# A change to a kernel

A Trainium2 kernel in raw Bass. Each change is traced through the code before it is run; then its result is given, and at the end why.

## The inputs

From the reference program:

~~~python
kernel_name = 'mk_vit_tower_d2_tok_img512_r4_66d335'
~~~

The reference program's inputs, by name, type and shape:

~~~text
x: float32 [8, 32, 32, 29]
L0_tok_W: float32 [29, 128]
L0_attn_Wq: float32 [128, 128]
L0_attn_bq: float32 [128]
L0_attn_Wk: float32 [128, 128]
L0_attn_bk: float32 [128]
L0_attn_Wv: float32 [128, 128]
L0_attn_bv: float32 [128]
L0_attn_Wo: float32 [128, 128]
L0_attn_bo: float32 [128]
L0_attn_gamma: float32 [128]
L0_attn_beta: float32 [128]
L0_ffn_attn_w: float32 [128, 1]
L0_ffn_attn_b: float32 [1]
L0_ffn_gate_w: float32 [128, 8]
L0_ffn_gate_b: float32 [8]
L0_ffn_w1: float32 [8, 128, 512]
L0_ffn_b1: float32 [8, 512]
L0_ffn_w2: float32 [8, 512, 128]
L0_ffn_b2: float32 [8, 128]
L1_attn_W_qkv: float32 [128, 384]
L1_attn_b_qkv: float32 [384]
L1_attn_W_proj: float32 [128, 128]
L1_attn_b_proj: float32 [128]
L1_ffn_Wr: float32 [128, 8]
L1_ffn_W1: float32 [8, 128, 512]
L1_ffn_b1: float32 [8, 512]
L1_ffn_W2: float32 [8, 512, 128]
L1_ffn_b2: float32 [8, 128]
~~~

## The kernel

This version passes the check below. Parts that the changes do not touch are left out, as marked.

~~~python
from contextlib import ExitStack
import concourse.bass as bass
from concourse import mybir
F32 = mybir.dt.float32
F32R = mybir.dt.float32r
BF16 = mybir.dt.bfloat16
I32 = mybir.dt.int32
U32 = mybir.dt.uint32
ALU = mybir.AluOpType
ACT = mybir.ActivationFunctionType
AX = mybir.AxisListType.X
P = 128
EPS = 1e-5
CH = 512
TPC = CH // P
ROW = P + 2
LIMIT = 60.0
class Tally:
    def __init__(self, start, parity=0):
        self.start, self.count, self.parity = start, 0, parity
    def next(self):
        self.count += 1
        return self.start + self.count
    def buffer(self):
        return (self.parity + self.count + 1) % 2
    def ends(self, count):
        assert self.count == count, (self.count, count)
class Core:
    def __init__(self, nc, ctx, tag):
        self.nc, self.ctx, self.tag = nc, ctx, tag
    def sb(self, name, shape, dt=F32):
        return self.ctx.enter_context(self.nc.sbuf_tensor(f"{self.tag}_{name}", shape, dt))
    def ps(self, name, shape):
        return self.ctx.enter_context(self.nc.psum_tensor(f"{self.tag}_{name}", shape, F32))
    def sem(self, name):
        return self.ctx.enter_context(self.nc.semaphore(f"{self.tag}_{name}"))
def split_f32r(nc, eng, hi, lo, src):
    nc.vector.tensor_copy(hi, src)
    eng.drain()
# ... lines 40 to 44 left out
def normalise(nc, dve, src, dst, stat, mv, veps, rs, var_done, rs_done, n, tiles=TPC):
# ... lines 46 to 51 left out
    nc.vector.tensor_scalar(veps[:, :], mv[:, :, 1], EPS, None, ALU.add).then_inc(var_done, 1)
    dve.wait_ge(rs_done, n)
    for i in range(tiles):
        last = nc.vector.tensor_scalar(dst(i), src(i), mv[:, i, 0:1], rs[:, i:i + 1], ALU.subtract, ALU.mult)
    return last
def moments(nc, dve, src, stat, mv, veps, var_done, tiles=TPC):
    for i in range(tiles):
        nc.vector.bn_stats(stat[:, i, :], src(i))
    dve.drain()
    for i in range(tiles):
        nc.vector.bn_aggr(mv[:, i, :], stat[:, i, :])
    dve.drain()
    nc.vector.tensor_scalar(veps[:, :], mv[:, :, 1], EPS, None, ALU.add).then_inc(var_done, 1)
def standardise(nc, src, dst, mv, rs, tiles=TPC):
# ... lines 66 to 71 stand in the diff
    KT = NH
    F = ins["xT"].shape[0]
    CPB = S // CH
    SCALE = float(DH) ** -0.5
# ... lines 76 to 82 stand in the diff
    UPP = 2 * KT
    BPP = UPP // 2
    assert T == NH == 8 and DH == 16 and CPB == 2
# ... lines 86 to 102 stand in the diff
        ks = [c.sb(f"ks{p}", [P, KT, HP * P], F32R) for p in range(2)]
        v = [c.sb(f"v{p}", [P, T, KT, 32]) for p in range(2)]
        n0 = [c.sb(f"n0{p}", [P, T, D]) for p in range(2)]
        xt = [c.sb(f"xt{p}", [F, S]) for p in range(2)]
# ... lines 107 to 121 left out
        most2, bound2, unsafe = c.sb("most2", [1, 2]), c.sb("bound2", [1, 1]), c.sb("unsafe", [1, 1], I32)
        parts = [c.sb(f"parts{p}", [D, 2, 2, HALF], F32R) for p in range(2)]
        stat_e, mv_e, veps_e, rs_e = c.sb("stat_e", [P, TPC, 6]), c.sb("mv_e", [P, TPC, 2]), c.sb("veps_e", [P, TPC]), c.sb("rs_e", [P, TPC])
        stat_f, mv_f, veps_f, rs_f = c.sb("stat_f", [P, TPC, 6]), c.sb("mv_f", [P, TPC, 2]), c.sb("veps_f", [P, TPC]), c.sb("rs_f", [P, TPC])
# ... lines 126 to 168 stand in the diff
        @block.sync
# ... lines 170 to 191 stand in the diff
            for i, n in enumerate(("Wq", "Wk", "Wv", "Wo")):
                sp.dma_start(w_raw[:, i, :], ins[n]).then_inc(w_in, 16)
            for i, n in enumerate(("bq", "bk")):
                sp.dma_start(bcol[:, i:i + 1], ins[n].rearrange("(d o) -> d o", o=1)).then_inc(w_in, 16)
            sp.dma_start(pieces_f[:, :], ins["pieces"]).then_inc(w_in, 16)
            for i, n in enumerate(("bv", "bo", "gamma", "beta", "attn_w")):
                sp.dma_start(brow[:, i, :], ins[n].rearrange("(o d) -> o d", o=1).broadcast_to([P, D])).then_inc(w_in, 16)
# ... lines 199 to 209 stand in the diff
                pool.wait_ge(var_e, b * CPB + (ch + 1))
                nc.gpsimd.tensor_tensor(rs_e[:, :], veps_e[:, :], half[:, 0:TPC], ALU.pow).then_inc(root_e, 1)
            def root_finish(b, half_, second):
                pool.wait_ge(var_f, b * 4 + (half_ * 2 + second + 1))
                nc.gpsimd.tensor_tensor(rs_f[:, :], veps_f[:, :], half[:, 0:TPC], ALU.pow).then_inc(root_f, 1)
            def embed_step(kind, ch, b):
                if kind == "E":
                    root_embed(b, ch)
                elif kind in ("q", "k"):
                    i = "qk".index(kind)
                    pool.wait_ge((qf_done, kf_done)[i], b * CPB + (ch + 1))
                    nc.gpsimd.tensor_tensor(sq[i][ch][:, :], qf[i][ch][:, :], qf[i][ch][:, :], ALU.mult).then_inc(sq_done, 1)
            def stream(b, half_):
                rows = [brow[:, i:i + 1, :].broadcast_to([P, TPC, D]) for i in (2, 3)]
                r = res[half_][:, :, :]
                tiles = bass.ds(b * T + half_ * TPC, TPC)
                pool.wait_ge(normal_done, b * 2 + (half_ + 1))
                nc.gpsimd.tensor_tensor(r, r, rows[0], ALU.mult)
                pool.drain()
                nc.gpsimd.tensor_tensor(r, r, rows[1], ALU.add)
                pool.drain()
                nc.gpsimd.tensor_tensor(H[:, tiles, :], H[:, tiles, :], r, ALU.add).then_inc(stream_done, 1)
            def finish(part, b, half_):
                if part == "add_bias":
                    root_finish(b, half_, 0)
                elif part == "normal":
                    stream(b, half_)
                elif part == "moments":
                    root_finish(b, half_, 1)
            def batch(b, par, prior, more):
                for m in range(BURSTS):
# ... lines 241 to 253 stand in the diff
                pool.drain()
                pool.sem_inc(cleared, 2)
# ... lines 256 to 266 stand in the diff
                for u in range(UNITS):
                    act.wait_ge(qk_done, b * UNITS + (u + 1))
                    act.wait_ge(pv_done, b * UNITS + (u + 1))
                    nc.scalar.activation(probs[u % NPR][:, :], psS[score_buffer(u)][:, :, :].rearrange("p a n -> p (a n)"),
                                         ACT.Exp).then_inc(exp_done, 1)
            act.sem_inc(kparts_out, 16)
            act.wait_ge(cleared, 2)
            for ch in range(CPB):
                redistribute(act, 0, 0, 1, ch)
            rounds(batch)
        @block.tensor
        def _(pe):
            def embed_step(kind, ch, b, par, ps):
                n = b * CPB + (ch + 1)
                if kind == "E":
                    pe.wait_ge(x_in[par], (b + (2 - par)) * 8)
# ... lines 283 to 285 left out
                    last.then_inc(emb_ps, 1)
# ... lines 287 to 291 left out
                elif kind in ("q", "k"):
                    pe.wait_ge(nt_done, n)
                    hi, lo, done = (wq_hi, wq_lo, q_ps) if kind == "q" else (wk_hi, wk_lo, k_ps)
                    product(nc, ps, hi[:, :], lo[:, :], nT_hi[ch][:, :], nT_lo[ch][:, :]).then_inc(done, 1)
# ... lines 296 to 305 left out
                    last.then_inc(v_ps, 1)
            def keys(b, par, h, kt, rows):
                hp, p = divmod(h, 2)
                return ks[par][64 * p:64 * p + rows, kt, hp * P:(hp + 1) * P]
# ... lines 310 to 316 stand in the diff
                        hp, p = divmod(h, 2)
                        rows, cols = slice(64 * p, 64 * p + KQ), slice(hp * P, (hp + 1) * P)
                        pe.wait_ge(pre_max, j * T + (b * (T * KT) + h + 1))
                        for a in range(2):
                            last = nc.tensor.matmul(psS[FREE[h % 2]][:, a, :], stage[rows, cols], ks[par][rows, 4 * a:4 * a + 4, cols],
                                                    start=True, stop=True)
                        last.then_inc(pre_qk, 1)
                pe.wait_ge(pre_max, (b + 1) * (T * KT) + 2)
                if read:
                    pe.wait_ge(psA_free, read)
                nc.tensor.transpose(psA[:, 0:P], negmax[:, :, :, :].rearrange("p q j h -> p (q j h)"), ident[:, :]).then_inc(gt_ps, 1)
                pe.wait_ge(gparts_done, b + 1)
            def rescue(b, par, read):
                pe.wait_ge(unsafe_done, b + 1)
                pe.sem_inc(waited, 1)
                with pe.If(pe.value_load(unsafe[0:1, 0:1], min_val=0, max_val=1)):
                    maximum(b, par, read)
# ... lines 334 to 342 stand in the diff
                    last = nc.tensor.matmul(psS[score_buffer(u)][:, p, :], ks[par][64 * p:64 * p + KG, kt, hp * P:(hp + 1) * P],
                                            queries(par, hp, p, a), start=True, stop=True)
                last.then_inc(qk_done, 1)
            def weigh(b, par, u):
                hp, rest = divmod(u, UPP)
                a, kt = divmod(rest, KT)
                if rest == 0:
                    pe.wait_ge(o_evac, b * HP + (hp + 1))
                for g in range(4):
                    p, cc = divmod(g, 2)
                    cols = p * CH + cc * HALF
# ... lines 354 to 371 stand in the diff
            def batch(b, par, prior, more):
                uses = psA_uses(b, prior)
                for m in range(BURSTS):
                    pe.wait_ge(exp_done, b * UNITS + (2 * m + 2))
                    if more and m == RESCUE:
                        rescue(b + 1, 1 - par, uses.next())
                        uses.count -= 1
# ... lines 379 to 394 stand in the diff
                if (kind, ch) == ("T", 0):
                    pe.wait_ge(wsplit, 1)
                if (kind, ch) == ("v", 0):
                    rescue(0, 0, 0)
                embed_step(kind, ch, 0, 0, FIRST_PS[kind, ch])
            pe.wait_ge(cleared, 2)
            for u in range(3):
# ... lines 402 to 411 stand in the diff
            dve.sem_inc(pre_qk, 1)
            dve.sem_inc(pre_max, 2)
            nc.vector.memset(worst[:, :, :], 0.0)
            nc.vector.memset(negmax[:, :, :, :], 0.0)
            def embed_read(kind, ch, b, par, ps, free):
                n = b * CPB + (ch + 1)
                dve.drain()
                if kind == "E":
                    dve.wait_ge(emb_ps, n)
                    read = nc.vector.tensor_tensor(H[:, bass.ds(b * T + ch * TPC, TPC), :], ps.rearrange("p (i d) -> p i d", d=D),
                                                   pe_tab[:, ch * TPC:(ch + 1) * TPC, :], ALU.add)
                elif kind == "T":
# ... lines 424 to 432 left out
                else:
                    dve.wait_ge(v_ps, n)
                    if b < 2 and ch == 0:
                        dve.wait_ge(cleared, (2, 4)[b])
                    read = nc.vector.tensor_tensor(v[par][:, ch * TPC:(ch + 1) * TPC, :, 0:DH], ps.rearrange("p (i j d) -> p i j d", j=KT, d=DH),
                                                   brow[:, 0:1, :].rearrange("p o (j d) -> p o j d", d=DH).broadcast_to([P, TPC, KT, DH]),
                                                   ALU.add)
                if free:
                    read.then_inc(psA_free, 1)
            def embed_rest(kind, ch, b, par):
                n = b * CPB + (ch + 1)
                if kind == "E":
                    dve.drain()
                    moments(nc, dve, lambda i: H[:, bass.ds(b * T + (ch * TPC + i), 1), :], stat_e, mv_e, veps_e, var_e)
                elif kind == "T":
                    dve.drain()
                    nc.vector.tensor_copy(nT_hi[ch][:, :], nT[ch][:, :])
                    dve.drain()
# ... lines 451 to 457 stand in the diff
                    nc.vector.tensor_copy(hi, src).then_inc((qf_done, kf_done)[i], 1)
                    dve.drain()
                    nc.vector.tensor_tensor(lo, src, hi.bitcast(F32), ALU.subtract).then_inc((qparts_done, kparts_done)[i], 1)
                elif kind == "N" and ch == CPB - 1:
# ... lines 462 to 476 left out
            def finish(part, b, half_):
                rows = [brow[:, i:i + 1, :].broadcast_to([P, TPC, D]) for i in range(5)]
                r = res[half_]
                tiles = bass.ds(b * T + half_ * TPC, TPC)
                dve.drain()
                if part == "add_bias":
                    nc.vector.tensor_tensor(r[:, :, :], r[:, :, :], rows[1], ALU.add)
                    dve.drain()
                    moments(nc, dve, lambda i: r[:, i, :], stat_f, mv_f, veps_f, var_f)
                elif part == "normal":
                    dve.wait_ge(root_f, b * 4 + (half_ * 2 + 1))
                    standardise(nc, lambda i: r[:, i, :], lambda i: r[:, i, :], mv_f, rs_f).then_inc(normal_done, 1)
                elif part == "moments":
                    dve.wait_ge(stream_done, b * 2 + (half_ + 1))
                    moments(nc, dve, lambda i: H[:, bass.ds(b * T + (half_ * TPC + i), 1), :], stat_f, mv_f, veps_f, var_f)
                    nc.vector.tensor_copy(mean1[:, tiles], mv_f[:, :, 0])
                elif part == "second":
                    dve.wait_ge(root_f, b * 4 + (half_ * 2 + 2))
                    standardise(nc, lambda i: H[:, bass.ds(b * T + (half_ * TPC + i), 1), :], lambda i: r[:, i:i + 1, :], mv_f, rs_f)
                    nc.vector.tensor_copy(rstd1[:, tiles], rs_f[:, :])
                elif part == "score":
                    nc.vector.tensor_tensor(r[:, :, :], r[:, :, :], rows[4], ALU.mult)
# ... lines 499 to 505 stand in the diff
                    for p in range(2):
                        rows = slice(64 * p, 64 * p + KQ)
                        nc.vector.tensor_copy(stage[rows, :].unsqueeze(1), qs[b % 2][rows, bass.ds(j, 1), :]).then_inc(staged, 1)
                    for h in range(T):
                        dve.wait_ge(pre_qk, j * T + (b * (T * KT) + h + 2))
                        dve.sem_inc(waited, 1)
                        nc.vector.tensor_reduce(negmax[:, h % 2, bass.ds(j, 1), h // 2], psS[FREE[h % 2]][:, :, :].rearrange("p a n -> p (a n)"),
                                                AX, ALU.max, negate=True).then_inc(pre_max, 1)
                dve.wait_ge(gt_ps, b + 1)
                nc.vector.tensor_copy(gf[:, :], psA[0:64, 0:P])
                dve.drain()
                nc.vector.tensor_copy(gparts[:, 0, :], gf[:, :])
                dve.drain()
                nc.vector.tensor_tensor(gparts[:, 1, :], gf[:, :], gparts[:, 0, :].bitcast(F32), ALU.subtract)
            def no_maximum():
                dve.sem_inc(pre_max, T * KT)
                dve.sem_inc(gt_ps, 1)
                dve.sem_inc(pre_qk, T * KT)
                dve.sem_inc(staged, 2 * KT)
                nc.vector.memset(gparts[:, :, :].bitcast(F32), 0.0)
# ... lines 526 to 532 stand in the diff
                    maximum(b)
                with dve.Else():
                    no_maximum()
                dve.drain()
# ... lines 537 to 557 stand in the diff
                nc.vector.tensor_tensor(res[t // TPC][:, t % TPC:t % TPC + 2, :], psA[:, 0:2 * P].rearrange("p (q d) -> p q d", q=2),
                                        n0[par][:, t:t + 2, :], ALU.add).then_inc(psA_free, 1)
            def batch(b, par, prior, more):
                for m in range(BURSTS):
                    q, r = divmod(m, BPP)
                    if r == BPP - 1:
# ... lines 564 to 585 stand in the diff
            embed_read("E", 0, 0, 0, FIRST_PS["E", 0], False)
            embed_rest("E", 0, 0, 0)
            embed_read("E", 1, 0, 0, FIRST_PS["E", 1], False)
# ... lines 589 to 596 left out
            dve.sem_inc(wsplit, 1)
# ... lines 598 to 602 left out
                embed_rest(kind, ch, 0, 0)
            dve.drain()
            dve.sem_inc(psA_free, 1)
# ... lines 606 to 615 stand in the diff
    nc.vector.tensor_tensor(more, theirs, mine, ALU.is_gt)
    nc.vector.tensor_tensor(same, theirs, mine, ALU.is_equal)
    dve.drain()
    nc.vector.tensor_tensor(same, same, lower.unsqueeze(1).broadcast_to(shape), ALU.mult)
    dve.drain()
    nc.vector.tensor_tensor(more, more, same, ALU.add)
    dve.drain()
    return nc.vector.tensor_reduce(out, more, AX, ALU.add)
# ... lines 624 to 645 left out
def expert_items(nc, c, block, items, ident, rows, raw1, raw2, rawb1, rawb2, out_func, rows_wait, rows_next, weigh,
# ... lines 647 to 660 left out
    hi_done, x_done, h_ps, g_done, lo_done, y_ps, y_done, t_read = (c.sem(n) for n in "hi_done x_done h_ps g_done lo_done y_ps y_done t_read".split())
# ... lines 662 to 665 left out
        def hidden(it, k, then=None):
# ... lines 667 to 697 left out
    def _(pe):
# ... lines 699 to 714 left out
        def second(it, k, n):
# ... lines 716 to 740 left out
        pe.sem_inc(y_ps, 2)
        pe.sem_inc(t_ps, 2)
# ... lines 743 to 750 left out
    def _(dve):
        def split_x(it, k):
            j, b = items.x_of(it, k), xb(it, k)
            dve.wait_ge(hi_done, j + 1)
            nc.vector.tensor_tensor(x_lo[b][:, :], psX[:, :], x_hi[b][:, :].bitcast(F32), ALU.subtract).then_inc(x_done, 1)
# ... lines 756 to 766 left out
        def low(it, k, n):
            m, i = it * R + k, k % 2
            dve.wait_ge(g_done, m * NB + (n + 1 + NB))
            nc.vector.tensor_tensor(g_lo[i][:, n, :], g[:, n, :], g_hi[i][:, n, :].bitcast(F32), ALU.subtract).then_inc(lo_done, 1)
        def body(it, k, does):
# ... lines 772 to 774 left out
            for n in range(NB):
                if does(1):
                    low(*items.at(it, k, 1), n)
                due, step, ahead = others[n]
                if due:
                    step(*items.at(it, k, ahead))
        dve.sem_inc(g_done, NB)
        dve.sem_inc(lo_done, NB)
        dve.sem_inc(y_done, 2)
        dve.sem_inc(t_read, 1)
# ... lines 785 to 797 left out
def sequence_gates(nc, H, mean1, rstd1, score1, gate, chosen, ins, B, S, D):
    E = ins["w1"].shape[0]
    T = S // P
    NT = B * T
    K = 2
    assert E == B == 8
    with ExitStack() as ctx:
# ... lines 805 to 809 left out
        spread = c.sb("spread", [P, NT, B])
# ... lines 811 to 823 left out
        tab_in, mx_done, pool_done, exp_done, gate_out, gate_in, pe_gate, dve_gate = (c.sem(n) for n in (
# ... lines 825 to 827 left out
        def _(sp):
            for dst, n in ((own[:, :, :], "own"), (lower[:, :, :], "lower"), (places[:, :, :, :], "places")):
                sp.dma_start(dst, ins[n]).then_inc(tab_in, 16)
            sp.dma_start(attn_b[:, :], ins["attn_b"].rearrange("(o d) -> o d", o=1).broadcast_to([P, 1])).then_inc(tab_in, 16)
            sp.dma_start(gate_w[:, :], ins["gate_w"]).then_inc(tab_in, 16)
            sp.dma_start(gate_b[:, :], ins["gate_b"].rearrange("(o d) -> o d", o=1).broadcast_to([B, E])).then_inc(tab_in, 16)
            sp.dma_start(ident_b[:, :], ins["ident"][0:B, 0:B]).then_inc(tab_in, 16)
# ... lines 835 to 838 left out
            sp.dma_start(gate[:, :, :], d_gate.rearrange("(o b) k -> o b k", o=1).broadcast_to([P, B, K])).then_inc(gate_in, 16)
# ... lines 840 to 846 left out
        def _(act):
            act.wait_ge(dve_gate, 1)
            nc.scalar.activation(e_sc[:, :, :], sc[:, :, :], ACT.Exp).then_inc(exp_done, 1)
            act.wait_ge(dve_gate, 6)
            nc.scalar.activation(pr[:, 0, :], lg[:, :], ACT.Exp, bias=nmx[:, :]).then_inc(exp_done, 1)
# ... lines 852 to 864 left out
        def _(dve):
# ... lines 866 to 871 left out
            nc.vector.tensor_tensor(sc[:, :, :], sc[:, :, :], mx_all[:, :].unsqueeze(2).broadcast_to([P, B, T]), ALU.subtract).then_inc(dve_gate, 1)
            dve.wait_ge(exp_done, 1)
            nc.vector.tensor_reduce(zs[:, :], e_sc[:, :, :], AX, ALU.add).then_inc(dve_gate, 1)
# ... lines 875 to 884 left out
            nc.vector.tensor_tensor(spread[:, :, :], own[:, :, :], e_sc[:, :, :].rearrange("p b t -> p (b t)").unsqueeze(2).broadcast_to([P, NT, B]),
                                    ALU.mult).then_inc(dve_gate, 1)
# ... lines 887 to 894 left out
            dve.wait_ge(exp_done, 2)
# ... lines 896 to 919 left out
            nc.vector.tensor_scalar(g2[:, :], g2[:, :], rsm[:, :], None, ALU.mult).then_inc(dve_gate, 1)
def sequence_experts(nc, H, ident, mean1, rstd1, gate, chosen, ins, B, S, D):
    E, _, HID = ins["w1"].shape
    NB = HID // P
    T = S // P
    CPB = S // CH
    K = 2
    assert NB == 4 and CPB == 2
    with ExitStack() as ctx:
# ... lines 929 to 934 left out
        step, f_done, x_ps, t_ps, w1_done, w2_done = (c.sem(n) for n in "step f_done x_ps t_ps w1_done w2_done".split())
        raw1_in, raw2_in = ([c.sem(f"{n}{r}") for r in range(K)] for n in ("raw1_in", "raw2_in"))
# ... lines 937 to 939 left out
        def _(sp):
# ... lines 941 to 951 left out
            with sp.Fori(0, B - 1) as b:
                for r in range(K):
                    for which, done in ((1, w1_done), (2, w2_done)):
                        sp.wait_ge(done, b * K + (r + 1))
                        sp.sem_inc(step, 1)
# ... lines 957 to 976 left out
        expert_items(nc, c, block, items, ident, lambda it, k: f, raw1, raw2, rawb1, rawb2, ACT.Gelu, rows_wait, rows_next, weigh,
                     raw1_in, raw2_in, w1_done, w2_done, x_ps, t_ps, NB, D)
def send_rows(pool, queue, rows, idx, k, T, sent):
    for t in range(T):
        pool.indirect_dma_start(queue, bass.IndirectOffsetOnAxis(ap=idx[:, k, t:t + 1], axis=0), rows[:, k, t, :], None).then_inc(sent, 16)
def block_attention(nc, H, queue, counts, row, idx, sent, ident, half, ins, B, S, D):
    SB = 32
    SG = P // SB
    T = S // P
    G = SB // SG
    E = ins["Wr"].shape[1]
    CPB = S // CH
    K = 2
# ... lines 990 to 993 left out
    with ExitStack() as ctx:
# ... lines 995 to 1003 left out
        before, all_ones = c.sb("before", [P, P]), c.sb("all_ones", [P, P])
# ... lines 1005 to 1013 left out
        same, left, pos, both = (c.sb(n, [P, T, E]) for n in ("same", "left", "pos", "both"))
# ... lines 1015 to 1020 left out
        psO = [c.ps(f"psO{i}", [P, CH]) for i in range(2)]
        psS, psR = c.ps("psS", [P, CH]), c.ps("psR", [P, CH])
        SC, TE = G * SB, T * E
        (w_in, cleared, ready, var_x, root_x, var_z, root_z, f_done, x_ps, hi_done, x_done, xt_done, qk_ps, qk_done, v_ps, v_done, s_ps,
         sub_done, exp_done, diag_done, o_ps, o_done, p_ps, h_done, zn_done, z_ps, z_done, l_ps, gap_done, ex_done, row_done, sel_done,
         pos_ps, slot_done) = (c.sem(n) for n in (
# ... lines 1027 to 1032 left out
        def _(sp):
            for dst, n in ((w_qk[:, :, :], "Wqk"), (w_v[:, :], "Wv1"), (w_proj[:, :], "Wproj"), (w_r[:, :], "Wr"),
                           (bcol[:, :], "b_qkv"), (rev[:, :, :], "rev"), (before[:, :], "before"), (base[:, :, :], "base"),
                           (place_of[:, :, :], "place_of")):
                sp.dma_start(dst, ins[n]).then_inc(w_in, 16)
            sp.dma_start(brow[:, :].rearrange("o (i d) -> o i d", d=D),
                         ins["b_proj"].rearrange("(o i d) -> o i d", o=1, i=1).broadcast_to([1, TPC, D])).then_inc(w_in, 16)
        @block.gpsimd
        def _(pool):
# ... lines 1042 to 1044 left out
            def send(n, lo, hi):
                pool.wait_ge(slot_done, n + 1)
                pool.wait_ge(row_done, n + 1)
                for i in range(lo, hi):
                    k, t = divmod(i, T)
                    pool.indirect_dma_start(queue, bass.IndirectOffsetOnAxis(ap=idx[n % NROW][:, k, t:t + 1], axis=0),
                                            row[n % NROW][:, k, t, :], None).then_inc(sent[n % NROW], 16)
# ... lines 1052 to 1070 left out
        def _(act):
# ... lines 1072 to 1091 left out
            def values(n):
                for h in range(2):
                    act.wait_ge(v_ps, n * 2 + (h + 1))
                    nc.scalar.activation(v[:, h * TPC:(h + 1) * TPC, :], psX[h][:, :].rearrange("p (i d) -> p i d", d=D), ACT.Copy).then_inc(v_done, 1)
# ... lines 1096 to 1142 left out
        def _(pe):
            def turn(n):
                pe.wait_ge(f_done, n + 1)
                for ch in range(CPB):
                    if n:
                        pe.wait_ge(v_done, (n - 1) * 2 + (ch + 1))
                    for i in range(TPC):
                        last = nc.tensor.transpose(psX[ch][:, i * P:(i + 1) * P], f[n % 2][:, ch * TPC + i, :], ident[:, :])
                    last.then_inc(x_ps, 1)
# ... lines 1152 to 1157 left out
            def project(n, ch):
                pe.wait_ge(x_done, n * CPB + (ch + 1))
                cols = slice(ch * CH, (ch + 1) * CH)
                for i in range(2):
                    if ch:
                        pe.wait_ge(qk_done, n * 4 + (i + 1))
                    product(nc, psQ[i][:, :], w_hi[:, i, :], w_lo[:, i, :], x_hi[:, cols], x_lo[:, cols]).then_inc(qk_ps, 1)
            def place(src, s):
                return src[:, s * SB:(s + 1) * SB]
            def values(n):
                pe.wait_ge(xt_done, n * CPB + CPB)
                for g in range(G):
                    last = nc.tensor.matmul(psX[g // TPC][:, g % TPC * D:(g % TPC + 1) * D], xT[:, g * P:(g + 1) * P], w_v[:, :], start=True, stop=True)
                    if g % TPC == TPC - 1:
                        last.then_inc(v_ps, 1)
# ... lines 1173 to 1243 left out
        def _(dve):
            def tile(n, i):
                return H[:, bass.ds(n * T + i, 1), :]
            def moments_of(n, norm, var):
                stat, mv, veps, _ = norm
# ... lines 1249 to 1268 left out
            def weights(b):
# ... lines 1270 to 1278 left out
                for a in range(SG):
                    rows = slice(a * SB, (a + 1) * SB)
                    last = nc.vector.transpose(diag[rows, :, rows], pr[rows, :, :])
                last.then_inc(diag_done, 1)
            def add(b):
# ... lines 1284 to 1361 left out
def plan_tiles(nc, queue, counts, row, idx, sent, tile_e, tile_row, ins, E, B, S, D):
    STRIDE = B * S + CH
    N = tile_e.shape[1]
    M = B * S // CH
    with ExitStack() as ctx:
# ... lines 1367 to 1370 left out
        tiles, ends = c.sb("tiles", [1, 1, E]), c.sb("ends", [1, 1, E])
        over, part = c.sb("over", [1, N, E]), c.sb("part", [1, N, E])
# ... lines 1373 to 1438 left out
def token_experts(nc, queue, result, tile_e, tile_row, ident, ins, B, S, D):
    E, _, HID = ins["W1"].shape
    NB = HID // P
    N = tile_e.shape[1]
    assert NB == 4 and N % 4 == 0
    with ExitStack() as ctx:
# ... lines 1445 to 1449 left out
        rows = [c.sb(f"rows{i}", [P, TPC, ROW]) for i in range(2)]
# ... lines 1451 to 1453 left out
        step, x_ps, t_ps, w1_done, w2_done, meta_done, out_ready, waited = (c.sem(n) for n in "step x_ps t_ps w1_done w2_done meta_done out_ready waited".split())
# ... lines 1455 to 1517 left out
def add_results(nc, H, result, out, B, S, D):
    T = S // P
    with ExitStack() as ctx:
# ... lines 1521 to 1523 left out
        both, summed, stored = c.sem("both"), c.sem("summed"), c.sem("stored")
        with nc.Block() as block:
            def load(eng, k):
                for b in range(B):
                    rows = result[k * B * S + b * S:k * B * S + (b + 1) * S, :]
# ... lines 1529 to 1550 left out
def tower(nc, ins, out):
    B, S, D, NH = 8, 1024, 128, 8
    nc.disable_value_cache = True
    with ExitStack() as ctx:
        c = Core(nc, ctx, "all")
        H = c.sb("H", [P, B * S // P, D])
        ident = c.sb("ident", [P, P])
# ... lines 1558 to 1572 left out
        E = ins["Wr"].shape[1]
        K = 2
        counts = c.sb("counts", [P, E])
        tiles = -(-(K * B * S // CH + E - 1) // 4) * 4
        tile_e, tile_row = c.sb("tile_e", [1, tiles], I32), c.sb("tile_row", [1, tiles], I32)
        queue = nc.dram_tensor("queue", [E * (B * S + CH) + CH, ROW], F32).ap()
        result = nc.dram_tensor("result", [K * B * S, D], F32).ap()
        row = [c.sb(f"row{p}", [P, K, S // P, ROW]) for p in range(3)]
# ... lines 1581 to 1586 left out
def host(inputs):
# ... lines 1588 to 1591 left out
    S, D = h * w, g["L0_tok_W"].shape[1]
# ... lines 1593 to 1602 left out
    E, B = 8, b
# ... lines 1604 to 1615 left out
    CH, K = 512, 2
    M, N = b * S // CH, -(-(K * b * S // CH + 7) // 4) * 4
# ... lines 1618 to 1624 left out
    T = S // 128
# ... lines 1626 to 1631 left out
def kernel(**inputs):
# ... lines 1633 to 1636 left out
    shape = inputs["x"].shape
    S, D = shape[1] * shape[2], inputs["L0_tok_W"].shape[1]
# ... lines 1639 to 1644 left out
~~~

## The check

Each version is built for the chip and then run in the instruction-level simulator with its race detector on. The run must end, and the outputs must be finite and agree with the reference within bounds. A version can fail by a data race, a semaphore race, a deadlock, NaN or inf, wrong values, a read of memory that it has not written, or a refusal by the build. The simulator fills memory that was never written with NaN and refuses most reads of bytes that still belong to an earlier tile.

## Change 1, to the kernel above

~~~diff
--- before.py
+++ after.py
@@ -66,6 +66,18 @@
     for i in range(tiles):
         last = nc.vector.tensor_scalar(dst(i), src(i), mv[:, i, 0:1], rs[:, i:i + 1], ALU.subtract, ALU.mult)
     return last
+def moments(nc, dve, src, stat, mv, veps, var_done, tiles=TPC):
+    for i in range(tiles):
+        nc.vector.bn_stats(stat[:, i, :], src(i))
+    dve.drain()
+    for i in range(tiles):
+        nc.vector.bn_aggr(mv[:, i, :], stat[:, i, :])
+    dve.drain()
+    nc.vector.tensor_scalar(veps[:, :], mv[:, :, 1], EPS, None, ALU.add).then_inc(var_done, 1)
+def standardise(nc, src, dst, mv, rs, tiles=TPC):
+    for i in range(tiles):
+        last = nc.vector.tensor_scalar(dst(i), src(i), mv[:, i, 0:1], rs[:, i:i + 1], ALU.subtract, ALU.mult)
+    return last
 def embed_and_attend(nc, H, ident, half, mean1, rstd1, score1, ins, B, S, D, NH):
     DH = D // NH
     T = S // P
@@ -76,7 +88,7 @@
     NPR, NSC = 4, 3
     HP = T // 2
     HALF = CH // 2
-    PIECES = ((0, 0, 0), (0, 1, 16), (1, 0, 32))
+    HIGH = (0, 1)
     KQ, KG = 48, 50
     UNITS = HP * 2 * KT
     BURSTS = UNITS // 2
@@ -86,17 +98,17 @@
     def score_buffer(u):
         u %= UNITS
         return u % NSC if u < 60 else (0, 1, 2, 1)[u - 60]
-    STEPS = {0: ("E", 0), 4: ("E", 1), 6: ("T", 0), 8: ("q", 0), 12: ("k", 0), 14: ("T", 1), 16: ("q", 1), 20: ("k", 1),
-             22: ("N", 0), 24: ("N", 1), 28: ("v", 0), 30: ("v", 1)}
+    STEPS = {1: ("E", 0), 3: ("E", 1), 5: ("T", 0), 7: ("q", 0), 9: ("k", 0), 11: ("T", 1), 13: ("q", 1), 15: ("k", 1),
+             17: ("N", 0), 19: ("N", 1), 27: ("v", 0), 29: ("v", 1)}
     FIRST = [("E", 0), ("E", 1), ("T", 0), ("q", 0), ("k", 0), ("T", 1), ("q", 1), ("k", 1), ("N", 0), ("N", 1), ("v", 0), ("v", 1)]
-    TURN, BACK, PROJECT = 1, 2, 3
-    RESCUE = 26
+    LATE = 2
+    RESCUE = 22
     FREE = (score_buffer(2 * RESCUE), score_buffer(2 * RESCUE + 1))
-    UPPER = {3: "add_bias", 7: "normal", 10: "moments", 11: "second", 13: "score"}
-    LOWER = {21: "add_bias", 23: "normal", 26: "moments", 27: "second", 29: "score"}
-    APPLY = {1: 0, 5: 1}
-    PSA_PAIR, PSA_EMBED = 3, len(STEPS)
-    PSA_BATCH = PSA_PAIR * HP + PSA_EMBED
+    UPPER = {2: ("moments", 0), 4: ("second", 0), 6: ("score", 0), 10: ("add_bias", 1), 12: ("normal", 1), 18: ("moments", 1), 23: ("second", 1),
+             25: ("score", 1)}
+    LOWER = {26: ("add_bias", 0), 28: ("normal", 0)}
+    APPLY = {2: 0, 4: 1}
+    PSA_BATCH = HP + len(STEPS)
     with ExitStack() as ctx:
         c = Core(nc, ctx, "a0")
         qs = [c.sb(f"qs{p}", [P, KT, HP * P], F32R) for p in range(2)]
@@ -126,43 +138,57 @@
         negmax = c.sb("negmax", [P, 4, KT, HP])
         gf = c.sb("gf", [64, P])
         gparts = c.sb("gparts", [64, 2, P], F32R)
-        o_sb = c.sb("o_sb", [P, CH])
+        o_t, o_n = c.sb("o_t", [P, CH // 32, 32]), c.sb("o_n", [P, CH])
+        rden, ctxT = c.sb("rden", [P, CH // 32]), c.sb("ctxT", [D, 2, P])
         stage = c.sb("stage", [P, HP * P], F32R)
-        rden = c.sb("rden", [P, 4, 4])
-        ctx_tm, ctxT = c.sb("ctx_tm", [P, 2, KT, DH]), c.sb("ctxT", [D, 2, P])
         res = [c.sb(f"res{p}", [P, TPC, D]) for p in range(2)]
         dq = [nc.dram_tensor(f"qparts{p}", [D, 2, 2, HALF], F32).ap() for p in range(2)]
         dk = [nc.dram_tensor(f"kparts{p}", [D, 2, 2, HALF], F32).ap() for p in range(2)]
+        dctx = nc.dram_tensor("contexts", [D, 2, P], F32).ap()
         psS = [c.ps(f"psS{p}", [P, 2, CH]) for p in range(NSC)]
         psO, psA = c.ps("psO", [P, CH]), c.ps("psA", [P, CH])
         (tok_in, pe_in, w_in, wsplit, x_in0, x_in1, emb_ps, var_e, root_e, var_f, root_f, n0_done, nt_ps, nt_done, q_ps, k_ps, v_ps,
-         psA_free, cleared, normal_done, stream_done, qparts_done, kparts_done, qparts_out, kparts_out, stack_in, pre_qk, pre_max, gt_ps,
-         gparts_done, guard_in, qk_done, exp_done, pv_done, o_evac, ht_ps, ctx_done, ct_ps, ctxT_done, staged,
+         psA_free, cleared, normal_done, stream_done, qparts_done, kparts_done, qparts_out, kparts_out, stack_in0, stack_in1, pre_qk, pre_max, gt_ps,
+         gparts_done, guard_in, qk_done, exp_done, pv_done, o_evac, norm_done, ctx_out, ctx_in, staged,
          op_done, sq_done, n_ps, waited, qf_done, kf_done, unsafe_done) = (c.sem(n) for n in (
             "tok_in pe_in w_in wsplit x_in0 x_in1 emb_ps var_e root_e var_f root_f n0_done nt_ps nt_done q_ps k_ps v_ps "
-            "psA_free cleared normal_done stream_done qparts_done kparts_done qparts_out kparts_out stack_in pre_qk pre_max gt_ps "
-            "gparts_done guard_in qk_done exp_done pv_done o_evac ht_ps ctx_done ct_ps ctxT_done staged "
+            "psA_free cleared normal_done stream_done qparts_done kparts_done qparts_out kparts_out stack_in0 stack_in1 pre_qk pre_max gt_ps "
+            "gparts_done guard_in qk_done exp_done pv_done o_evac norm_done ctx_out ctx_in staged "
             "op_done sq_done n_ps waited qf_done kf_done unsafe_done").split())
-        x_in = (x_in0, x_in1)
+        x_in, stack_in = (x_in0, x_in1), (stack_in0, stack_in1)
         N_W = 12
-        STACK = 16 * 2 * 2 * len(PIECES) * CPB
+        STACK = 16 * 2 * 2 * 2
         GUARD = 16 * 4
         def rounds(batch):
             for b in range(B):
                 batch(b, b % 2, b > 0, b + 1 < B)
-        def redistribute(eng, b, par, kind, ch):
+        def store_parts(eng, b, kind, ch):
             done, out, dram = ((qparts_done, qparts_out, dq), (kparts_done, kparts_out, dk))[kind]
             eng.wait_ge(done, b * CPB + ch + 1)
             eng.dma_start(dram[ch], parts[kind][:, :, :, :].bitcast(F32)).then_inc(out, 16)
+        def load_parts(eng, b, par, kind, ch):
+            out, dram = ((qparts_out, dq), (kparts_out, dk))[kind]
             eng.wait_ge(out, (b * CPB + ch) * 16 + 32)
-            src = dram[ch].rearrange("(j d) a p t -> d j a p t", d=DH)
+            both = dram[ch].rearrange("(j d) a p t -> p (d a) j t", d=DH)
+            high = dram[ch].rearrange("(j d) a p t -> p d a j t", d=DH)[:, :, HIGH[kind], :, :]
             for p in range(2):
-                for piece in PIECES:
-                    rows = slice(64 * p + piece[2], 64 * p + piece[2] + DH)
-                    eng.dma_start((qs, ks)[kind][par][rows, :, ch * HALF:(ch + 1) * HALF].bitcast(F32),
-                                  src[:, :, piece[kind], p, :]).then_inc(stack_in, 16)
+                for row, src in ((0, both[p]), (2 * DH, high[p])):
+                    rows = slice(64 * p + row, 64 * p + row + src.shape[0])
+                    eng.dma_start((qs, ks)[kind][par][rows, :, ch * HALF:(ch + 1) * HALF].bitcast(F32), src).then_inc(stack_in[ch], 16)
+        def redistribute(eng, b, par, kind, ch):
+            store_parts(eng, b, kind, ch)
+            load_parts(eng, b, par, kind, ch)
+        def send_guard(eng, b, par):
+            eng.wait_ge(gparts_done, b + 1)
+            for p in range(2):
+                for i in range(2):
+                    row = 64 * p + KQ + i
+                    eng.dma_start(qs[par][row:row + 1, :, :].bitcast(F32).rearrange("o j (h t) -> o (j h) t", t=P),
+                                 gparts[32 * p:32 * p + 32, i, :].bitcast(F32)).then_inc(guard_in, 16)
+        def wait_guard(eng, b):
+            eng.wait_ge(guard_in, (b + 1) * GUARD)
         def psA_uses(b, prior):
-            return Tally(b * PSA_BATCH - PSA_PAIR) if prior else Tally(0)
+            return Tally(b * PSA_BATCH - LATE) if prior else Tally(0)
         FIRST_BANKS = [psA[:, :], psO[:, :]] + [psS[i][:, a, :] for i in range(NSC) for a in range(2)] + [psS[0][:, 0, :], psS[0][:, 1, :], psO[:, :], psA[:, :]]
         FIRST_PS = {step: FIRST_BANKS[i] for i, step in enumerate(FIRST)}
         block = ctx.enter_context(nc.Block())
@@ -170,22 +196,29 @@
         def _(sp):
             def load_x(b, par):
                 sp.dma_start(xt[par][:, :], ins["xT"][:, bass.ds(b * S, S)]).then_inc(x_in[par], 16)
-            def send_guard(b, par):
-                sp.wait_ge(gparts_done, b + 1)
+            def spread(pair):
+                sp.wait_ge(norm_done, pair + 1)
                 for p in range(2):
-                    for i in range(2):
-                        row = 64 * p + KQ + i
-                        sp.dma_start(qs[par][row:row + 1, :, :].bitcast(F32).rearrange("o j (h t) -> o (j h) t", t=P),
-                                     gparts[32 * p:32 * p + 32, i, :].bitcast(F32)).then_inc(guard_in, 16)
+                    for cc in range(2):
+                        row = 64 * p + 32 * cc
+                        sp.dma_start(dctx[64 * cc:64 * cc + 64, p, :].rearrange("(i d) t -> d i t", d=DH),
+                                     o_n[row:row + DH, :].rearrange("d (i t) -> d i t", t=P)).then_inc(ctx_out, 16)
+                sp.wait_ge(ctx_out, (pair + 1) * 4 * 16)
+                if pair:
+                    sp.wait_ge(op_done, pair)
+                sp.dma_start(ctxT[:, :, :], dctx).then_inc(ctx_in, 16)
             def batch(b, par, prior, more):
-                if more:
-                    if b + 2 < B:
-                        sp.wait_ge(emb_ps, (b + 1) * CPB)
-                        load_x(b + 2, par)
-                    for ch in range(CPB):
-                        for kind in range(2):
-                            redistribute(sp, b + 1, 1 - par, kind, ch)
-                    send_guard(b + 1, 1 - par)
+                if prior:
+                    spread(b * HP - 1)
+                if b + 2 < B:
+                    sp.wait_ge(emb_ps, (b + 1) * CPB)
+                    load_x(b + 2, par)
+                for q in range(CPB):
+                    if more:
+                        redistribute(sp, b + 1, 1 - par, 0, q)
+                        redistribute(sp, b + 1, 1 - par, 1, q)
+                    spread(b * HP + q)
+                spread(b * HP + 2)
             sp.dma_start(w_tok[:, :], ins["Wtok"]).then_inc(tok_in, 16)
             load_x(0, 0)
             sp.dma_start(pe_tab[:, :, :], ins["pe"].rearrange("(t p) d -> p t d", p=P)).then_inc(pe_in, 16)
@@ -199,11 +232,11 @@
             load_x(1, 1)
             sp.sem_inc(qparts_out, 16)
             sp.wait_ge(cleared, 2)
-            for ch in range(CPB):
-                redistribute(sp, 0, 0, 0, ch)
-            send_guard(0, 0)
+            redistribute(sp, 0, 0, 0, 0)
+            redistribute(sp, 0, 0, 0, 1)
             sp.wait_ge(cleared, 4)
             rounds(batch)
+            spread(B * HP - 1)
         @block.gpsimd
         def _(pool):
             def root_embed(b, ch):
@@ -241,13 +274,15 @@
                     if more and m in STEPS:
                         embed_step(*STEPS[m], b + 1)
                     if prior and m in UPPER:
-                        finish(UPPER[m], b - 1, 1)
+                        part, half_ = UPPER[m]
+                        finish(part, b - 1, half_)
                     if m in LOWER:
-                        finish(LOWER[m], b, 0)
+                        part, half_ = LOWER[m]
+                        finish(part, b, half_)
+                    if more and m == RESCUE - 1:
+                        send_guard(pool, b + 1, 1 - par)
             def clear(par):
-                nc.gpsimd.memset(v[par][:, :, :, :], 0.0)
-                pool.drain()
-                nc.gpsimd.memset(v[par][:, :, :, DH:DH + 1], 1.0)
+                nc.gpsimd.memset(v[par][:, :, :, DH:], 1.0)
                 for q in range(2):
                     pool.drain()
                     nc.gpsimd.memset(ks[par][64 * q + 32:64 * q + 64, :, :].bitcast(F32), 1.0)
@@ -256,11 +291,12 @@
             clear(0)
             for kind, ch in FIRST:
                 embed_step(kind, ch, 0)
+            send_guard(pool, 0, 0)
             pool.drain()
             clear(1)
             rounds(batch)
-            for part in UPPER.values():
-                finish(part, B - 1, 1)
+            for part, half_ in UPPER.values():
+                finish(part, B - 1, half_)
         @block.scalar
         def _(act):
             def batch(b, par, prior, more):
@@ -310,7 +346,8 @@
             def queries(par, hp, p, a):
                 return qs[par][64 * p:64 * p + KG, :, hp * P:(hp + 1) * P].rearrange("k (c a i) t -> k c a i t", c=2, a=2)[:, :, a, :, :]
             def maximum(b, par, read):
-                pe.wait_ge(stack_in, (b + 1) * STACK)
+                for ch in range(CPB):
+                    pe.wait_ge(stack_in[ch], (b + 1) * STACK)
                 with pe.Fori(0, KT) as j:
                     pe.wait_ge(staged, j * 2 + (b * 2 * KT + 2))
                     for h in range(T):
@@ -334,9 +371,10 @@
             def scores(b, par, u):
                 if u >= UNITS:
                     b, par, u = b + 1, 1 - par, u - UNITS
+                if u % (UNITS // CPB) == 0:
+                    pe.wait_ge(stack_in[u // (UNITS // CPB)], (b + 1) * STACK)
                 if u == 0:
-                    pe.wait_ge(stack_in, (b + 1) * STACK)
-                    pe.wait_ge(guard_in, (b + 1) * GUARD)
+                    wait_guard(pe, b)
                 hp, rest = divmod(u, UPP)
                 a, kt = divmod(rest, KT)
                 for p in range(2):
@@ -354,18 +392,8 @@
                     last = nc.tensor.matmul(psO[32 * g:32 * g + 32, a * HALF:(a + 1) * HALF], v[par][:, 2 * hp + p, kt, :],
                                             probs[u % NPR][:, cols:cols + HALF], start=(kt == 0), stop=(kt == KT - 1))
                 last.then_inc(pv_done, 1)
-            def turn(pair):
-                pe.wait_ge(o_evac, pair + 2)
-                for i in range(4):
-                    last = nc.tensor.transpose(psA[:, i * P:(i + 1) * P], o_sb[:, i * P:(i + 1) * P], ident[:, :])
-                last.then_inc(ht_ps, 1)
-            def turn_back(pair):
-                pe.wait_ge(ctx_done, pair + 1)
-                for p in range(2):
-                    last = nc.tensor.transpose(psA[:, p * P:(p + 1) * P], ctx_tm[:, p, :, :].rearrange("p j d -> p (j d)"), ident[:, :])
-                last.then_inc(ct_ps, 1)
             def project(pair):
-                pe.wait_ge(ctxT_done, pair + 1)
+                pe.wait_ge(ctx_in, (pair + 1) * 16)
                 for p in range(2):
                     last = nc.tensor.matmul(psA[:, p * P:(p + 1) * P], ctxT[:, p, :], w_raw[:, 3, :], start=True, stop=True)
                 last.then_inc(op_done, 1)
@@ -379,16 +407,16 @@
                     for u in (2 * m + 3, 2 * m + 4):
                         if u < UNITS or more:
                             scores(b, par, u)
+                    q, r = divmod(m, BPP)
+                    pair = b * HP + (q - LATE)
+                    if r == 0 and pair >= 0:
+                        pe.wait_ge(psA_free, uses.next())
+                        project(pair)
                     for u in (2 * m, 2 * m + 1):
                         weigh(b, par, u)
-                    q, r = divmod(m, BPP)
-                    pair = b * HP + (q - 1)
                     if more and m in STEPS:
                         pe.wait_ge(psA_free, uses.next())
                         embed_step(*STEPS[m], b + 1, 1 - par, psA[:, :])
-                    if r in (TURN, BACK, PROJECT) and (q or prior):
-                        pe.wait_ge(psA_free, uses.next())
-                        {TURN: turn, BACK: turn_back, PROJECT: project}[r](pair)
             pe.sem_inc(pv_done, NPR)
             pe.wait_ge(tok_in, 16)
             for kind, ch in FIRST:
@@ -402,10 +430,10 @@
                 scores(0, 0, u)
             pe.wait_ge(psA_free, 1)
             rounds(batch)
-            uses = Tally((B - 1) * PSA_BATCH - PSA_PAIR + PSA_PAIR * HP)
-            for step in (turn, turn_back, project):
+            uses = Tally((B - 1) * PSA_BATCH - LATE + HP)
+            for pair in range(B * HP - LATE, B * HP):
                 pe.wait_ge(psA_free, uses.next())
-                step(B * HP - 1)
+                project(pair)
         @block.vector
         def _(dve):
             dve.sem_inc(o_evac, 1)
@@ -451,7 +479,7 @@
                     nc.vector.tensor_tensor(nT_lo[ch][:, :], nT[ch][:, :], nT_hi[ch][:, :].bitcast(F32), ALU.subtract).then_inc(nt_done, 1)
                 elif kind in ("q", "k"):
                     i = "qk".index(kind)
-                    hi, lo = (parts[i][:, a, :, :].rearrange("d p (l t) -> d l p t", t=P) for a in range(2))
+                    hi, lo = (parts[i][:, a, :, :].rearrange("d p (l t) -> d l p t", t=P) for a in (HIGH[i], 1 - HIGH[i]))
                     src = qf[i][ch][:, :].rearrange("d (l p t) -> d l p t", p=2, t=P)
                     dve.drain()
                     dve.wait_ge((qparts_out, kparts_out)[i], n * 16)
@@ -499,7 +527,8 @@
                     dve.drain()
                     nc.vector.tensor_reduce(score1[:, tiles], r[:, :, :], AX, ALU.add)
             def maximum(b):
-                dve.wait_ge(stack_in, (b + 1) * STACK)
+                for ch in range(CPB):
+                    dve.wait_ge(stack_in[ch], (b + 1) * STACK)
                 with dve.Fori(0, KT) as j:
                     dve.wait_ge(pre_qk, j * T + (b * (T * KT) + 1))
                     dve.sem_inc(waited, 1)
@@ -526,7 +555,7 @@
             def guard(b):
                 dve.drain()
                 if b:
-                    dve.wait_ge(guard_in, b * GUARD)
+                    wait_guard(dve, b - 1)
                 dve.wait_ge(unsafe_done, b + 1)
                 dve.sem_inc(waited, 1)
                 with dve.If(dve.value_load(unsafe[0:1, 0:1], min_val=0, max_val=1)):
@@ -537,21 +566,16 @@
                 dve.sem_inc(gparts_done, 1)
             def out_of_psum(b, hp):
                 dve.wait_ge(pv_done, b * UNITS + ((hp + 1) * UPP + NPR))
-                nc.vector.tensor_copy(o_sb[:, :], psO[:, :]).then_inc(o_evac, 1)
+                nc.vector.transpose(o_t[:, :, :].rearrange("p k e -> p (k e)"), psO[:, :]).then_inc(o_evac, 1)
             def divide(pair):
-                dve.wait_ge(ht_ps, pair + 1)
-                o = psA[:, :].rearrange("p (i g e) -> p i g e", i=4, e=32)
-                nc.vector.reciprocal(rden[:, :, :].unsqueeze(3), o[:, :, :, DH:DH + 1])
-                dve.drain()
-                nc.vector.tensor_tensor(ctx_tm[:, :, :, :].rearrange("p q (c i) d -> p i (q c) d", c=2), o[:, :, :, 0:DH],
-                                        rden[:, :, :].unsqueeze(3).broadcast_to([P, 4, 4, DH]), ALU.mult).then_inc(psA_free, 1)
-                dve.drain()
-                dve.sem_inc(ctx_done, 1)
-            def evacuate(pair):
-                dve.wait_ge(ct_ps, pair + 1)
-                nc.vector.tensor_copy(ctxT[:, :, :], psA[:, 0:2 * P].rearrange("p (q t) -> p q t", q=2)).then_inc(psA_free, 1)
-                dve.drain()
-                dve.sem_inc(ctxT_done, 1)
+                dve.drain()
+                nc.vector.reciprocal(rden[:, :].unsqueeze(2), o_t[:, :, DH:DH + 1])
+                dve.drain()
+                nc.vector.tensor_tensor(o_t[:, :, 0:DH], o_t[:, :, 0:DH], rden[:, :].unsqueeze(2).broadcast_to([P, CH // 32, DH]), ALU.mult)
+                dve.drain()
+                if pair:
+                    dve.wait_ge(ctx_out, pair * 4 * 16)
+                nc.vector.transpose(o_n[:, :], o_t[:, :, :].rearrange("p k e -> p (k e)")).then_inc(norm_done, 1)
             def add_input(pair, par, hp):
                 dve.wait_ge(op_done, pair + 1)
                 t = 2 * hp
@@ -564,22 +588,20 @@
                         out_of_psum(b, q)
                     if more and m in STEPS:
                         embed_read(*STEPS[m], b + 1, 1 - par, psA[:, :], True)
-                    if q or prior:
-                        pair, hp = b * HP + (q - 1), (q - 1) % HP
-                        if r == TURN:
-                            divide(pair)
-                        elif r == BACK:
-                            evacuate(pair)
-                        elif r == PROJECT:
-                            add_input(pair, par if q else 1 - par, hp)
+                    if r == 0 and (q >= LATE or prior):
+                        add_input(b * HP + (q - LATE), par if q >= LATE else 1 - par, (q - LATE) % HP)
+                    if r == 0 and (q or prior):
+                        divide(b * HP + (q - 1))
                     if more and m in STEPS:
                         embed_rest(*STEPS[m], b + 1, 1 - par)
                     if more and m in APPLY:
                         embed_apply(APPLY[m], b + 1, 1 - par)
                     if prior and m in UPPER:
-                        finish(UPPER[m], b - 1, 1)
+                        part, half_ = UPPER[m]
+                        finish(part, b - 1, half_)
                     if m in LOWER:
-                        finish(LOWER[m], b, 0)
+                        part, half_ = LOWER[m]
+                        finish(part, b, half_)
                     if more and m == RESCUE - 1:
                         guard(b + 1)
             dve.wait_ge(pe_in, 16)
@@ -606,10 +628,11 @@
             rounds(batch)
             out = B * HP - 1
             divide(out)
-            evacuate(out)
-            add_input(out, (B - 1) % 2, HP - 1)
-            for part in UPPER.values():
-                finish(part, B - 1, 1)
+            for part, half_ in UPPER.values():
+                if (part, half_) == ("add_bias", 1):
+                    for pair in range(B * HP - LATE, B * HP):
+                        add_input(pair, (B - 1) % 2, pair % HP)
+                finish(part, B - 1, half_)
 def rank(nc, dve, out, more, same, p, lower):
     shape = list(more.shape)
     mine, theirs = p.unsqueeze(3).broadcast_to(shape), p.unsqueeze(2).broadcast_to(shape)
~~~

### Trace

1. Hunks in order.
 - Second copies of `moments` and `standardise`, same bodies.
 - `PIECES` becomes `HIGH = (0, 1)`.
 - `STEPS`, `UPPER`, `LOWER`, `APPLY`, `RESCUE` and `PSA_BATCH` are renumbered; `LATE = 2`.
 - `o_sb`, `ctx_tm` and their semaphores go; `o_t`, `o_n`, DRAM `dctx`, `norm_done`, `ctx_out`, `ctx_in` come.
 - `stack_in` splits per chunk, `STACK = 128`.
 - `redistribute` splits into store and load, with new row packing.
 - `send_guard` moves to the gpsimd queue.
 - SP gains `spread`.
 - `clear` fills `v[..., DH:]` with 1.0.
 - PE loses `turn` and `turn_back`; `project` moves to r == 0 and runs two pairs late.
 - DVE transposes psO, divides in `o_t`, transposes back, and calls `add_input` two pairs late.
 - The tail follows the same scheme.

2. Sizes: T = 8, HP = 4, KT = 8, so UNITS = 64, BURSTS = 32, UPP = 16, BPP = 8. r == 0 falls on m = 0, 8, 16, 24.

3. Does the new row packing still form hi·hi + hi·lo + lo·hi? For q, a=0 is hi; for k, `HIGH[1]` = 1, so a=0 is lo. `"(j d) a p t -> p (d a) j t"` puts q_hi·k_lo on even rows and q_lo·k_hi on odd rows of 0..31. Rows 32..47 are `high`, giving hi·hi. Shapes [32,8,256] and [16,8,256] match their destinations, and d stride 1024 = 2·512 merges with a. Per chunk there are 2 kinds × 2 p × 2 DMAs × 16 = 128 = `STACK`. The arithmetic is sound.

4. Are the context rows right? Group g = 2p+cc holds psO rows 32g..32g+31. The 32×32 block transpose puts the feature in e, so `o_t[:, :, DH:DH + 1]` is the denominator for each token. The `v` columns 16..31 are all 1.0, so the unused features are finite. After the second transpose, rows 64p+32cc+d go to `dctx[64*cc + 16*i + d, p, t]`. The old `(c i) d` order gives 64c+16i+d, the same row.

5. PSUM counts: PSA_BATCH = 4+12 = 16. Batch 0 releases psA 2+12 times and the prologue adds 1, total 15. Batch 1's first wait is 16−2+1 = 15. Batch 2: 31 against 15+16. Tail: 7·16−2+4+1 = 115, against 1+14+96+4 = 115. No use is miscounted.

6. Can `spread` deadlock? `spread(b*HP)` needs `norm_done` from m=8 and `op_done` ≥ 4b, which is project(4b−1), also m=8. `spread(b*HP+1)` needs m=16 and `spread(b*HP+2)` m=24; SP's chunk 1 redistribution (m=13, 15) sits between `spread(b*HP)` and `spread(b*HP+1)`. `divide(pair)` waits `ctx_out` of the pair before it, already sent. The chain only looks backwards.

7. Is rescue at m=22 safe? FREE = buffers of u=44 and 45, i.e. 2 and 0; PE has waited `exp_done` for 46 units, and 47, 48 are issued only afterwards. DVE's `guard` runs at m=21, after N at 19. In order.

8. Is `dctx` overwritten while the ctxT load still reads it? In the loop `add_input(pair)` precedes `divide(pair+1)` in the same burst, and it follows project, which waited `ctx_in`. In the tail `divide(31)` precedes `add_input(30)`, so spread(31)'s stores have no semaphore tying them to load 30. Both are on the SP queue. The Trainium skill's DMA page promises finished earlier reads only within one queue of one SDMA engine, and nothing across the 16. A possible race, not excluded.

9. Same question for `dq[1]`. PE waits `stack_in[1]` at u == 32, issued at m=14 (2·14+4). The ("q", 1) step is now at m=13, where scores are 29 and 30. So the batch b+1 store to `dq[1]`, and the later q loads that increment `stack_in[1]`, carry no order after PE's batch b wait. In batch 0 the k loads come from the Activation queue, so the count 128 could in principle be met by mixed increments. In time the loads were issued almost a batch earlier, so the data would be right; whether the detector objects turns on its view of the queues. Possible, not certain.

10. `res` order. Pairs hp 0, 1 are added at m=16, 24, then `("add_bias", 0)` at 26. Pairs hp 2, 3 of batch b−1 are added at m=0 and m=8 of batch b, then `("add_bias", 1)` at 10. `("score", 0)` at 6 finishes with `res[0]` before m=16. The residual buffers hold.

11. What of `n0`, which `add_input` also reads? It holds two parities, `n0 = [... for p in range(2)]`. At q=0 and q=1 the pair belongs to batch b−1, read as `1 - par`. Batch b+1 uses the same parity: `embed_apply(APPLY[m], b + 1, 1 - par)`. So the apply for chunk ch must come after the last read of its tiles 4ch..4ch+3.

12. Old timing: `add_input` of pair 4b−1 (t = 6) ran at r == PROJECT = 3, q = 0, m = 3. `APPLY = {1: 0, 5: 1}` rewrote tiles 4..7 at m=5, after it. Safe.

13. New timing, b=1, par=1. m=0: `add_input(2, 0, 2)` reads `n0[0][:, 4:6, :]`. m=2: chunk 0 apply writes tiles 0..3, whose readers finished at m=16 and 24 of batch 0. m=4: `APPLY = {2: 0, 4: 1}` runs `embed_apply(1, 2, 0)`, filling batch 2's chunk 1. m=8: q=1 is below LATE, so `add_input(3, 0, 3)` reads `n0[0][:, 6:8, :]` for batch 0, four bursts after the overwrite.

14. Could `embed_apply` write elsewhere? Its body is left out. However, it takes ch, batch and parity, its chunk 1 call follows ("E", 1) at m=3 and precedes ("T", 1) at m=11, and no printed line fills `n0`. The two-deep `n0` leaves no other home for the normalised input that T consumes. A third copy does not exist.

15. Extent: b=1..6 have both `prior` and `more`, so tiles 6 and 7 of batches 0..5 get another batch's normalised input as residual. DVE runs both instructions in program order with drains between, so no race arises from this and all values are finite. The residual passes through normalisation into H, scores and routing: an error of order one.

16. Weighing: the `n0` overwrite is certain on every schedule and yields finite wrong numbers. The DRAM reuse in steps 8 and 9 and the `stack_in[1]` count are only possible faults. The forecast is wrong values, with a race report as the alternative.

Verdict before the run: it gives wrong values (chance of passing: 7 in 100).

### Result

The version failed with a semaphore race.

~~~text
SemaphoreRace: SP (I-132) increments semaphore 127:a0_stack_in1 from 128 to 144 and is not ordered after PE (I-2818)'s wait for it >= 128, which can be met by Activation (I-896) (incremented it to 80), Activation (I-897) (incremented it to 96), Activation (I-898) (incremented it to 112), Activation (I-899) (incremented it to 128) and also by Activation (I-897) (incremented it to 96), Activation (I-898) (incremented it to 112), Activation (I-899) (incremented it to 128) and this update: on hardware the wait may pass after either.
~~~

## Trying a fix

Step 9 found it: SP I-132, a batch 1 ("q", 1) load, raises `a0_stack_in1` from 128 to 144, unordered after PE I-2818's wait at u == 32. Moving ("q", 1) to m=14 orders it. Steps 8 and 13 name two further faults, mended as well.

~~~diff
--- before.py
+++ after.py
@@ -99,5 +99,5 @@
         u %= UNITS
         return u % NSC if u < 60 else (0, 1, 2, 1)[u - 60]
-    STEPS = {1: ("E", 0), 3: ("E", 1), 5: ("T", 0), 7: ("q", 0), 9: ("k", 0), 11: ("T", 1), 13: ("q", 1), 15: ("k", 1),
+    STEPS = {1: ("E", 0), 3: ("E", 1), 5: ("T", 0), 7: ("q", 0), 9: ("k", 0), 11: ("T", 1), 14: ("q", 1), 15: ("k", 1),
              17: ("N", 0), 19: ("N", 1), 27: ("v", 0), 29: ("v", 1)}
     FIRST = [("E", 0), ("E", 1), ("T", 0), ("q", 0), ("k", 0), ("T", 1), ("q", 1), ("k", 1), ("N", 0), ("N", 1), ("v", 0), ("v", 1)]
@@ -108,5 +108,5 @@
              25: ("score", 1)}
     LOWER = {26: ("add_bias", 0), 28: ("normal", 0)}
-    APPLY = {2: 0, 4: 1}
+    APPLY = {2: 0, 8: 1}
     PSA_BATCH = HP + len(STEPS)
     with ExitStack() as ctx:
@@ -199,4 +199,6 @@
             def spread(pair):
                 sp.wait_ge(norm_done, pair + 1)
+                if pair:
+                    sp.wait_ge(op_done, pair)
                 for p in range(2):
                     for cc in range(2):
@@ -205,6 +207,4 @@
                                      o_n[row:row + DH, :].rearrange("d (i t) -> d i t", t=P)).then_inc(ctx_out, 16)
                 sp.wait_ge(ctx_out, (pair + 1) * 4 * 16)
-                if pair:
-                    sp.wait_ge(op_done, pair)
                 sp.dma_start(ctxT[:, :, :], dctx).then_inc(ctx_in, 16)
             def batch(b, par, prior, more):
~~~

At m=14 PE calls `scores` for u == 32, with its wait, before the q product that leads to SP's loads, which also orders reuse of `dq[1]`. Chunk 1's apply at m=8 follows `add_input` and precedes ("T", 1) at 11. The earlier `op_done` wait protects `dctx`; project(30) needs nothing from spread(31), so no deadlock follows. PSA_BATCH stays 16. Left-out embed bodies and untested later batches remain the risk. Chance of passing: 80 in 100.

The patched version passed the check.

The run confirms that the three edits together end the race and give right values; it was not run on a chip. No run tested any of the three edits alone. The m = 14 edit cures the reported fault and keeps the per-chunk waits. It gives up one burst of lead for ("q", 1); the `op_done` edit holds the context stores until the previous pair's projection. Waiting for both chunks at u == 0 would also do, with less of the split kept. The forecast that DRAM reuse and `n0` are ordered rests partly on left-out embed bodies.

## Why change 1 failed

The rule that decides the case: an increment that a wait did not count is safe when it is ordered after the wait, or after the increments that the wait counted. Here it was neither. PE issues the product that leads to the new increment at m = 13, before its wait at m = 14. The counted increments come from two queues, nothing is ordered across DMA engines, and SP waits for none of the counted Activation loads before it issues its own. Before the change, PE waited for every piece at u == 0, ahead of any projection of the next batch.

The Trainium skill's DMA page says that DMAs sharing a semaphore can fill a count early and leave stale data. On a chip the last counted batch 0 load would have to lag about thirteen bursts, so harm is possible but was not run.

The trace in hindsight. Step 9 found the pair, m = 13 against m = 14, and the mixed increments. It then argued that early issue makes the data right and left the matter to how the detector views the queues. Early issue is not an order, and SP and Activation are different queues. Its "almost a batch earlier" also does not fit batch 0, whose loads are issued ahead of burst 0, less than half of the 32 bursts before the wait. The check's own list names "a semaphore race" as a failure.

Step 16 then ranked it below the `n0` overwrite as "only possible". The missing order exists on every schedule, and it arises in batch 0, before the `n0` overwrite of batch 1 and before any output comparison.

The `n0` overwrite of steps 13 to 15 follows from the printed order only if `embed_apply`, whose body is left out, fills `n0`, so step 16's "certain" was too strong. The first run stopped before showing it, and the patched version moved that apply to m = 8, so neither run shows whether the values would have been wrong. The same holds for step 8's tail reuse of `dctx`, which the earlier `op_done` wait now orders. Step 9's reuse of `dq[1]` is ordered too, since PE now waits for the older loads before it issues the projection that leads to the store.

To carry over. When a wait on a cumulative DMA semaphore moves later in a batch, check that the next batch's first increment of that semaphore is ordered after the wait, or after all the increments that the wait counts. Early issue of the older DMAs does not supply that order.
